# A change to a kernel

A Trainium2 kernel in raw Bass. Each change is traced through the code before it is run; then its result is given, and at the end why.

## The inputs

The reference program's inputs, by name, type and shape:

~~~text
x: float32 [2500, 512]
src: int32 [40000]
dst: int32 [40000]
edge_type_10: int32 [40000]
edge_weight: float32 [40000]
L0_gnn_Wq: float32 [2, 512, 512]
L0_gnn_bq: float32 [2, 512]
L0_gnn_Wk: float32 [2, 512, 512]
L0_gnn_bk: float32 [2, 512]
L0_gnn_Wv: float32 [2, 512, 512]
L0_gnn_bv: float32 [2, 512]
L0_gnn_Ws: float32 [2, 512, 512]
L0_gnn_bs: float32 [2, 512]
L0_gnn_W1: float32 [512, 1024]
L0_gnn_b1: float32 [1024]
L0_gnn_W2: float32 [1024, 512]
L0_gnn_b2: float32 [512]
L0_gnn_ln_g: float32 [512]
L0_gnn_ln_b: float32 [512]
~~~

## The kernel

This version passes the check below. Parts that the changes do not touch are left out, as marked.

~~~python
import concourse.bass as bass
from concourse import mybir
from contextlib import ExitStack
F32 = mybir.dt.float32
F32R = mybir.dt.float32r
U8 = mybir.dt.uint8
BF16 = mybir.dt.bfloat16
I32 = mybir.dt.int32
ALU = mybir.AluOpType
ACT = mybir.ActivationFunctionType
AX = mybir.AxisListType
P = 128
NODES, EDGES, C, HEADS, LAYERS = 2500, 40000, 512, 8, 2
HID = 2 * C
D = C // HEADS
KC = C // P
# ... lines 17 to 19 left out
TPS = 2
# ... lines 21 to 27 left out
STEPS = SCORE_STEPS
TILES = STEPS * TPS
CHUNKS = P // HEADS
CT = -(-FINE // CHUNKS)
SCORED = CT * CHUNKS
SLOTS = CT * P
HALF = 8
TAIL = SCORE_STEPS % HALF
BODY = 2 * HALF
USES = BODY + 1
HALVES = -(-STEPS // HALF)
LISTED = HALVES * HALF
MIXED = -(-STEPS // BODY)
LONE = BLOCKS + BLOCKS % 2
RING, V_RING = HALF, BODY
# ... lines 43 to 49 stand in the diff
XS = 4
LOCALS = 4
BIASES = 4
KEY_BIAS = slice(96, 98)
NONE = 255
# ... lines 55 to 57 left out
BIG = 1e30
PAD_DST = 1 << 20
EPS = 1e-5
assert TILES == FINE and LISTED * TPS <= SCORED and LONE // TPS <= STEPS // BODY
assert SCORED <= FINE_TABLE and SCORED == -(-SCORE_STEPS // HALF) * HALF * TPS
Q_BY = 5
assert all(-(-i * FINE_ROWS // BLOCKS) // TPS >= HALF * (i - 1) + Q_BY for i in range(1, BLOCKS))
class Shared:
    pass
class Phase:
    def __init__(self, nc, stack, tag):
        self.nc, self.stack, self.tag, self.sems = nc, stack, tag, []
    def sb(self, name, shape, dt=F32):
        return self.stack.enter_context(self.nc.sbuf_tensor(f"{self.tag}_{name}", shape, dt))
    def ps(self, name, shape):
        return self.stack.enter_context(self.nc.psum_tensor(f"{self.tag}_{name}", shape, F32))
    def sem(self, name):
        self.sems.append(self.nc.alloc_semaphore(f"{self.tag}_{name}"))
# ... lines 76 to 81 left out
    def link(ins):
        count[0] += 1
        ins.then_inc(sem, 1)
        eng.wait_ge(sem, count[0])
    return link
def eight_values(nc, engine, row, n, largest):
    return nc.values_load_multi_w_load_instructions(
        row[0:1, bass.ds(n, HALF)], engines=[engine], min_val=0, max_val=largest,
        skip_runtime_bounds_check_because="made on the chip as the number of a block, below BLOCKS for every step")[1]
def build_constants(nc, k):
    with ExitStack() as stack:
        ph = Phase(nc, stack, "const")
# ... lines 94 to 96 left out
        with nc.Block() as block:
            @block.gpsimd
            def _(pool):
                nc.gpsimd.iota(row_i[:], pattern=[[1, P]], base=0, channel_multiplier=0).then_inc(iotas_done, 1)
                nc.gpsimd.iota(col_i[:], pattern=[[0, 1]], base=0, channel_multiplier=1).then_inc(iotas_done, 1)
            @block.vector
            def _(dve):
# ... lines 104 to 107 left out
                nc.vector.tensor_copy(k.iota_row[:], row_i[:])
                link(nc.vector.tensor_copy(k.iota_col[:], col_i[:]))
                link(nc.vector.tensor_scalar(k.ident[:], k.iota_row[:], k.iota_col[:, 0:1], None, ALU.is_equal))
# ... lines 111 to 118 left out
def first_keys(nc, k):
    with ExitStack() as stack:
        ph = Phase(nc, stack, "keys0")
        KS = 4
        w_k = [ph.sb(f"w_k_{part}", [P, KC, C], F32R) for part in ("hi", "lo")]
# ... lines 124 to 129 left out
        flat_xt = lambda b, part: xt[:, b % XS, part].rearrange("p c n -> p (c n)")
# ... lines 131 to 140 left out
        first, size, begins, ends_at = (ph.sb(n, [P, BLOCKS]) for n in ("first", "size", "begins", "ends_at"))
# ... lines 142 to 145 left out
        before, sizes_before = ph.sb("before", [P, BLOCKS, BLOCKS]), ph.sb("sizes_before", [P, 2, BLOCKS, BLOCKS])
# ... lines 147 to 159 left out
        spare = 3 * SLOTS + 2
# ... lines 161 to 171 left out
        fresh, of_first, of_last = (marks[:, i * (SLOTS + 2):i * (SLOTS + 2) + n] for i, n in enumerate((SLOTS + 1, SLOTS, SLOTS)))
# ... lines 173 to 178 left out
        xt_ps = [ph.ps(f"xt_ps{i}", [P, C]) for i in range(2)]
        out_ps = [ph.ps(f"out_ps{i}", [P, C]) for i in range(2)]
# ... lines 181 to 191 left out
        dst_in, steps, counted, summed = (ph.sem(n) for n in ("dst_in", "steps", "counted", "summed"))
# ... lines 193 to 214 left out
        with nc.Block() as block:
            @block.sync
            def _(sp):
# ... lines 218 to 225 left out
                for b in range(BLOCKS):
# ... lines 227 to 247 left out
                    if b == BLOCKS - 2:
                        sp.wait_ge(fresh_known, 1)
                        sp.dma_start(k.fresh_d, fresh).then_inc(k.marks_out, 16)
# ... lines 251 to 261 left out
            def _(pool):
                pool.wait_ge(w_hi, 1)
                nc.gpsimd.tensor_tensor(k.wq[1][:], raw[:, 1], k.wq[0][:].bitcast(F32), ALU.subtract).then_inc(w_lo, 1)
                nc.gpsimd.memset(k.edge[:], 0.0).then_inc(edge_cleared, 1)
# ... lines 266 to 287 left out
            def _(pe):
                def turn(b):
# ... lines 290 to 346 left out
                for b in range(1, BLOCKS):
# ... lines 348 to 353 left out
                    if b == 1:
                        pe.wait_ge(counted, 1)
                        nc.tensor.matmul(small[:, 0:BLOCKS + 1], k.ones[:], count[:], start=True, stop=True).then_inc(summed, 1)
# ... lines 357 to 365 left out
            def _(act):
                def load_x(b):
                    act.dma_start(x[:, b % XS, :], k.x[b * P:(b + 1) * P, :]).then_inc(x_in[b % XS], 16)
                def high_part(b):
# ... lines 370 to 373 left out
                    nc.scalar.activation(flat_xt(b, 0), xt_ps[b % 2][:], ACT.Copy).then_inc(hi_ready, 1)
# ... lines 375 to 387 left out
                def spread_keys():
                    act.wait_ge(tables_taken, 1)
                    nc.scalar.copy(key8, by_chunk.unsqueeze(3).to_broadcast([P, CT, CHUNKS, HEADS])).then_inc(keys_ready, 1)
# ... lines 391 to 426 left out
            def _(dve):
# ... lines 428 to 430 left out
                def low_part(b):
                    dve.wait_ge(hi_ready, b + 1)
                    v.tensor_tensor(flat_xt(b, 1), xt_ps[b % 2][:], flat_xt(b, 0).bitcast(F32), ALU.subtract).then_inc(lo_ready, 1)
                def take_keys(b):
# ... lines 435 to 440 left out
                    v.tensor_tensor(k_out[:, u, :], out_ps[b % 2][:], bias_k[:], ALU.add).then_inc(out_done, 1)
# ... lines 442 to 453 left out
                def sizes():
                    dve.wait_ge(summed, 1)
# ... lines 456 to 572 left out
                def tile_numbers():
# ... lines 574 to 576 left out
                    dve.sem_inc(keys_known, 1)
# ... lines 578 to 603 left out
                def scale_starts():
                    v.tensor_scalar(fresh, starts, -BIG, None, ALU.mult).then_inc(fresh_known, 1)
# ... lines 606 to 689 left out
def gather_rows(nc, k, pool, table, rows, sources, index, held, first_index, wait_index, asked, arrived, rows_used, used, steps, begun=0):
# ... lines 691 to 696 left out
    def gather_half(half, turn, times, n_steps=HALF):
        wait_index(half, turn, times)
        for s in range(n_steps):
            pool.wait_ge(rows_used, used(half, turn, times, s))
            pool.sem_inc(asked, 1)
            slot = (HALF * turn + s) % ring
            for t in range(TPS):
                at = bass.IndirectOffsetOnAxis(ap=index[:, turn, s * TPS + t:s * TPS + t + 1], axis=0)
                nc.gpsimd.indirect_dma_start(rows[:, slot, t, :], None, table, at).then_inc(arrived[slot], 16)
    for turn in range(begun, turns if begun else 0):
        gather_half(turn, turn, 0)
    with pool.Fori(1 if begun else 0, halves // turns) as it:
        for turn in range(turns):
            gather_half(turns * it + turn, turn, it)
    for turn in range(halves % turns):
# ... lines 712 to 714 left out
def score(nc, k, layer):
    with ExitStack() as stack:
        ph = Phase(nc, stack, f"score{layer}")
# ... lines 718 to 725 left out
        if later:
            with ExitStack() as early:
                early.enter_context(nc.sbuf_tensor("score_pad", [P, BLOCKS * 2 * C - 2 * KC * C], F32))
                w_raw = early.enter_context(nc.sbuf_tensor("score_w_raw", [P, 2, KC, C], F32))
        q = ph.sb("q", [P, BLOCKS * 2 * C], F32R)
        hot = ph.sb("hot", [P, 2, PAIR], F32R)
# ... lines 732 to 755 left out
        with nc.Block() as block:
            @block.gpsimd
            def _(pool):
                gather_rows(nc, k, pool, k.k_d, rows, k.src_t[:], index, 1, first_index,
                            lambda half, turn, times: pool.wait_ge(index_ready, half + 1), asked, k.k_in, multiplied, lambda half, turn, times, s: HALF * half + s + 1, SCORE_STEPS)
# ... lines 761 to 768 left out
            def _(sp):
                def load_local(pair, slot):
                    sp.dma_start(local[:, slot, :], k.local_d[bass.ds(sp.snap(pair * PAIR), PAIR)].partition_broadcast(P)
                                 ).then_inc(local_in[slot], 16)
# ... lines 773 to 779 left out
                def store_skip(half, place):
                    node = first_node(place)
                    sp.wait_ge(skip_done, half + 1)
                    sp.dma_start(k.skip_d[layer][bass.ds(node, P), :], skip[:]).then_inc(skip_stored, 16)
# ... lines 784 to 805 left out
                def load_matrix(i):
                    sp.dma_start(w_raw[:, i], matrices[i][layer].rearrange("(c p) n -> p c n", p=P)).then_inc(w_raw_in[i], 16)
# ... lines 808 to 838 left out
            def _(pe):
                pe.sem_inc(q_ready, RING)
# ... lines 841 to 857 left out
                def body(it, sides):
                    for h in range(len(sides)):
# ... lines 860 to 862 left out
                        for s in range(HALF if len(sides) == 2 else TAIL):
# ... lines 864 to 866 left out
                            if s % HOT_STEPS == 0:
                                pe.wait_ge(hot_ready, PAIRS * half + s // HOT_STEPS + 1)
# ... lines 869 to 894 left out
            def _(dve):
                def multiply(step, s, times):
                    dve.wait_ge(k.k_in[s % RING], 16 * TPS * (gathered_before[s % RING] + times))
                    dve.wait_ge(q_ready, step)
                    dve.wait_ge(dve_summed, step)
                    nc.vector.tensor_tensor(prod[:, s % PRODS], q_ps[s % 2][:], rows[:, s % RING], ALU.mult
                                            ).then_inc(multiplied, 1)
                def add_up(n, step, s):
                    dve.wait_ge(multiplied, step)
                    nc.vector.tensor_reduce(
                        k.edge[:, bass.ds(n * TPS + 1, TPS), :],
                        prod[:, s % PRODS].rearrange("p t (h d) -> p t h d", d=D), AX.X, ALU.add
# ... lines 907 to 916 left out
                dve.sem_inc(index_ready, 1)
                dve.sem_inc(multiplied, RING)
                dve.sem_inc(dve_summed, PRODS + RING)
                dve.sem_inc(v_stored, 16)
                dve.sem_inc(v_done, 1)
                dve.sem_inc(skip_done, 1)
# ... lines 923 to 926 left out
                def body(it, sides, weights=False):
                    for h in range(len(sides)):
                        half = 2 * it + h
                        n = BODY * it + HALF * h
                        ends = len(sides) == 1
                        steps = TAIL if ends else HALF
                        step = None
                        for s in range(steps):
                            before, step = step, dve.snap(n + (s + RING + 1))
                            multiply(step, s, half + 1)
# ... lines 937 to 947 left out
                        add_up(n + steps - 1, step, steps - 1)
# ... lines 949 to 957 left out
            def _(act):
# ... lines 959 to 965 left out
                def one_hot(pair, part, slot, times):
                    act.wait_ge(local_in[part], 16 * times)
                    nc.scalar.activation(hot[:, slot, :], local[:, part, :], ACT.Square, bias=k.iota_col[:, 0:1], scale=-1.0
                                         ).then_inc(squared, 1)
                    act.wait_ge(squared, pair + 1)
                    nc.scalar.activation(hot[:, slot, :], hot[:, slot, :].bitcast(F32), ACT.Relu, bias=k.ones[:, 0:1], scale=-1.0
# ... lines 972 to 982 left out
                def body(it, sides, weights=False):
                    ends = len(sides) == 1
                    for s in range(TAIL if ends else BODY):
                        half = 2 * it + s // HALF
                        n = BODY * it + s
                        if s % HOT_STEPS == HOT_STEPS - 1 and not (ends and s >= TAIL - 2 * HOT_STEPS + 1):
                            ahead = s % HALF // HOT_STEPS + 2
# ... lines 990 to 1004 left out
def soften_collect(nc, k, layer):
    more = layer + 1 < LAYERS
    with ExitStack() as stack:
        ph = Phase(nc, stack, f"coll{layer}")
        ph.sb("rows_room", [P, V_RING, TPS, C])
        rows = k.v_ring
        seeds = [ph.sb(f"seeds{i}", [1, HEADS, CHUNKS]) for i in range(2)]
        carry = [ph.sb(f"carry{i}", [1, HEADS, CHUNKS]) for i in range(2)]
        carry_ch = [ph.sb(f"carry_ch{i}", [1, CHUNKS, HEADS]) for i in range(2)]
        carry_col = ph.sb("carry_col", [P, 2])
        TURNS = 2 * V_RING // HALF
# ... lines 1016 to 1032 stand in the diff
                raw = once.enter_context(nc.sbuf_tensor("coll_raw", [P, 2, KC // 2, C], F32))
                rows_raw = once.enter_context(nc.sbuf_tensor("coll_rows_raw", [BIASES, C], F32))
                rows_hi, rows_lo = (once.enter_context(nc.sbuf_tensor(f"coll_rows_{part}", [BIASES, C], F32R)) for part in ("hi", "lo"))
            xt = ph.sb("xt", [P, 2, 2, KC, P], F32R)
            x, skip = ph.sb("x", [P, C]), ph.sb("skip", [P, C])
            k_out = ph.sb("k_out", [P, 2, C])
            flat_xt = lambda u, part: xt[:, u, part].rearrange("p c n -> p (c n)")
            half_rows = lambda i: slice(i * KC // 2, (i + 1) * KC // 2)
            matrices, split_at = (k.Wk, k.Wq), (w_k, k.wq)
# ... lines 1042 to 1057 stand in the diff
        ends_ready, ends_turned = ph.sem("ends_ready"), ph.sem("ends_turned")
        carry_ready, carry_turned = ph.sem("carry_ready"), ph.sem("carry_turned")
        first_met, max_known, others_in = ph.sem("first_met"), ph.sem("max_known"), ph.sem("others_in")
        less_max, raised, back, steps = ph.sem("less_max"), ph.sem("raised"), ph.sem("back"), ph.sem("steps")
        e_known, cleared, fresh_in = ph.sem("e_known"), ph.sem("cleared"), ph.sem("fresh_in")
        gathered_before = [layer * -(-(STEPS - r) // V_RING) for r in range(V_RING)]
# ... lines 1064 to 1067 left out
        hot_ready, ev_dve, ev_act = ph.sem("hot_ready"), ph.sem("ev_dve"), ph.sem("ev_act")
        summed, added = ph.sem("summed"), ph.sem("added")
        e_taken, e_placed = ph.sem("e_taken"), ph.sem("e_placed")
        if more:
# ... lines 1072 to 1077 left out
        LOOPS = STEPS // BODY
        LAST_STEPS = STEPS % BODY
        READY = 2
        assert HALVES == 2 * LOOPS + 1 == BLOCKS - 1 + READY and LAST_STEPS < HALF and LAST_STEPS % HOT_STEPS == 0
        def steps_by(j, lone):
            pure = (j + 1) * (TILES - lone) // (BLOCKS * TPS)
            return pure + next(n for n in range(lone // TPS + 1) if n == lone // TPS or BODY * n - n >= pure)
        assert all(steps_by(j, lone) <= HALF * (j + READY) for j in range(BLOCKS - 1) for lone in range(0, LONE + 1, TPS))
        assert all(BODY * (j // 2) < HALF * (j + READY) for j in range(BLOCKS))
        scores = k.edge[:, 1:SCORED + 1, :].rearrange("p (c g) h -> p g c h", g=CT)
# ... lines 1088 to 1097 left out
        with nc.Block() as block:
            @block.gpsimd
            def _(pool):
                gather_rows(nc, k, pool, k.v_d, rows, k.step_src[:], index, TURNS - 1, first_index,
                            lambda half, turn, times: pool.wait_ge(index_in[turn], 16 * (times + 1)), asked, k.v_in, ev_dve,
                            lambda half, turn, times, s: 2 * USES * times + uses_before(turn) + s + 2 - turn % 2, STEPS, 1)
            @block.sync
            def _(sp):
                n = HALF * TPS
                sp.wait_ge(k.marks_out, 16 * 3)
                sp.dma_start(fresh[:, 0:SLOTS + 1], k.fresh_d).then_inc(fresh_in, 16)
                for i in range(2):
                    sp.dma_start(others[i][:], k.others_d[i]).then_inc(others_in, 16)
                def load(half, turn):
                    sp.dma_start(index[:, turn, :], k.step_src[:, bass.ds(half * n, n)]).then_inc(index_in[turn], 16)
                def load_when_free(half, turn, times=None):
                    count = USES + uses_before(turn - (TURNS - 1))
                    sp.wait_ge(ev_dve, count if times is None else 2 * USES * times + count)
                    load(half, turn % TURNS)
                def load_raw(m, i):
                    w = matrices[m][layer + 1].rearrange("(c p) n -> p c n", p=P)
# ... lines 1119 to 1121 left out
                def load_skip(j):
                    node = first_node(j)
                    wait_from(sp, x_ready, j)
                    sp.dma_start(skip[:], k.skip_d[layer][bass.ds(node, P), :]).then_inc(skip_in, 16)
# ... lines 1126 to 1134 left out
                def blocks_in(half, turn, times=None):
                    if times is not None:
                        load_when_free(half + (TURNS - 1), turn + TURNS - 1, times)
                    elif half + TURNS - 1 < HALVES:
                        load_when_free(half + TURNS - 1, half + TURNS - 1)
                    store_xt(half - (READY + 1), (turn + READY + 1) % 2)
                    if times is not None or half >= READY + 2:
                        store_k(half - (READY + 2), (turn + READY) % 2)
                    load_skip(half - (READY - 1))
                for turn in range(TURNS - 1):
                    sp.sem_inc(index_in[turn], 16)
                sp.wait_ge(first_index, 1)
                load(TURNS - 1, TURNS - 1)
                if not more:
                    with sp.Fori(1, HALVES // TURNS) as it:
                        for turn in range(TURNS):
                            load_when_free(TURNS * it + turn, turn, it)
                    for half in range(HALVES // TURNS * TURNS, HALVES):
                        load_when_free(half, half)
                else:
# ... lines 1155 to 1157 left out
                    for i, b in enumerate(bias_rows):
                        sp.dma_start(rows_raw[i:i + 1, :], b[layer + 1:layer + 2, :]).then_inc(rows_in, 16)
# ... lines 1160 to 1163 left out
                    for i in range(BIASES):
                        for part, at in ((rows_hi, 32 * i), (rows_lo, 32 * i + 1)):
                            sp.dma_start(k.bias[at:at + 1, :].bitcast(F32), part[i:i + 1, :].bitcast(F32)).then_inc(rows_put, 16)
# ... lines 1167 to 1172 left out
                    with sp.Fori(1, 4) as it:
                        for turn in range(4):
                            blocks_in(4 * it + turn, turn, it)
# ... lines 1176 to 1186 left out
            def _(pe):
                for n, piece in enumerate(PIECES):
                    pe.wait_ge(sorted_out, n + 1)
                    for g in piece:
                        last = nc.tensor.matmul(big[:, g * P:(g + 1) * P], fwd[:, g * P:(g + 1) * P], k.ident[:], is_transpose=True,
# ... lines 1192 to 1194 left out
                nc.tensor.matmul(small[0:1, 0:P], fwd[:, SLOTS - 1:SLOTS], k.ident[:], start=True, stop=True)
                nc.tensor.matmul(small[0:1, P:2 * P], bwd[:, 0:1], k.ident[:], start=True, stop=True).then_inc(ends_turned, 1)
# ... lines 1197 to 1202 left out
                for n in range(QUARTS + 1):
                    if n < QUARTS:
                        at = slice(n * QUART * P, min((n + 1) * QUART, CT) * P)
                        pe.wait_ge(max_known, n + 1)
                        nc.tensor.matmul(big[:, at], minus_ident[:], bwd[:, at], start=False, stop=True, skip_group_check=True).then_inc(less_max, 1)
                    if n > 0:
# ... lines 1209 to 1212 left out
                        for i in range(g, min(g + QUART, CT)):
                            last = nc.tensor.transpose(back_bank(n - 1)[:, (i - g) * P:(i - g + 1) * P], bwd[:, i * P:(i + 1) * P], k.ident[:])
                        last.then_inc(back, 1)
                def turn(j):
                    pe.wait_ge(x_ready, j + 1)
                    pe.wait_ge(lo_ready, j + 1)
                    for c in range(KC):
                        last = nc.tensor.transpose(xt_ps[:, c * P:(c + 1) * P], x[:, c * P:(c + 1) * P], k.ident[:])
                    last.then_inc(x_turned, 1)
                def key_product(j, u, items):
                    for i in items:
# ... lines 1224 to 1227 left out
                        last = side_product(nc, out_ps[u], xt[:, u], w_k, k.bias[KEY_BIAS, :], k.ones[KEY_BIAS, :].bitcast(F32R), c, m)
                        if i == SIDE - 1:
                            last.then_inc(product, 1)
                def body(it, turns, products, n_steps=BODY):
                    for s in range(n_steps):
                        h = s // HALF
                        if s % HOT_STEPS == 0:
                            pe.wait_ge(hot_ready, BODY // HOT_STEPS * it + s // HOT_STEPS + 1)
# ... lines 1236 to 1252 stand in the diff
                        if products[h]:
                            each = 2 if n_steps == BODY else -(-SIDE // n_steps)
                            key_product(2 * it + h - (READY + 1), (h + READY + 1) % 2,
                                        range(each * (s % HALF), min(each * (s % HALF) + each, SIDE)))
                        if turns[h] and s % HALF == 5:
                            turn(2 * it + h - READY)
                if not more:
                    with pe.Fori(0, LOOPS) as it:
                        body(it, (False, False), (False, False))
                    body(LOOPS, (False,), (False,), LAST_STEPS)
                else:
# ... lines 1264 to 1266 left out
                    with pe.Fori(3, LOOPS) as it:
                        body(it, (True, True), (True, True))
                    body(LOOPS, (True,), (True,), LAST_STEPS)
                    key_product(BLOCKS - 2, 0, range(SIDE))
                    turn(BLOCKS - 1)
                    key_product(BLOCKS - 1, 1, range(SIDE))
            @block.vector
            def _(dve):
                dve.sem_inc(ev_dve, USES)
                link = chain(dve, steps)
                v = nc.vector
                scan = lambda out, flags, data, first: v.tensor_tensor_scan(out, flags, data, first, ALU.add, ALU.max)
                before, after = fresh[:, 0:SLOTS], fresh[:, 1:SLOTS + 1]
                by_tile = fwd[:].rearrange("p (g c h) -> p g c h", g=CT, h=HEADS)
# ... lines 1281 to 1284 left out
                first = -BIG
                for n, piece in enumerate(PIECES):
                    at = slice(piece[0] * P, (piece[-1] + 1) * P)
                    dve.wait_ge(turned, n + 1)
                    link(scan(fwd[:, at], before[:, at], big[:, at], first))
                    first = fwd[:, at.stop - 1:at.stop]
                scan(flip(bwd), flip(after), flip(fwd), -BIG).then_inc(ends_ready, 1)
# ... lines 1292 to 1298 left out
                last_f = small[0:1, 0:P].rearrange("p (c h) -> p h c", h=HEADS)
                first_b = small[0:1, P:2 * P].rearrange("p (c h) -> p h c", h=HEADS)
# ... lines 1301 to 1311 left out
                for n in range(QUARTS + 1):
                    if n < QUARTS:
                        at = quarters[n]
                        v.scalar_tensor_tensor(bwd[:, at], others[0][:, at], carry_col[:, 0:1], bwd[:, at], ALU.add, ALU.max
                                               ).then_inc(first_met, 1)
                    if 0 < n <= QUARTS:
                        at = quarters[n - 1]
                        dve.wait_ge(first_met, n)
                        v.scalar_tensor_tensor(bwd[:, at], others[1][:, at], carry_col[:, 1:2], bwd[:, at], ALU.add, ALU.max
                                               ).then_inc(max_known, 1)
                def one_hot(pair, slot):
                    n = HOT_STEPS * TPS
                    nc.vector.tensor_tensor(hot[:, slot], iota_ps.unsqueeze(1).to_broadcast([P, n, P]),
                                            local_now[:, bass.ds(pair * n, n)].unsqueeze(2).to_broadcast([P, n, P]),
                                            ALU.is_equal).then_inc(hot_ready, 1)
                def place_e(half, u):
                    dve.wait_ge(e_taken, half + 1)
                    nc.vector.tensor_copy(e_ps[:, u], e_now[:, u]).then_inc(e_placed, 1)
                def weigh(n, s, times, half):
                    if s % HALF == 0:
                        dve.wait_ge(e_placed, half + 1)
                    dve.wait_ge(k.v_in[s % V_RING], 16 * TPS * (gathered_before[s % V_RING] + times))
                    nc.vector.tensor_tensor(
                        ev[:, s % EVS, :, 0:C].rearrange("p t (h d) -> p t h d", d=D),
                        rows[:, s % V_RING].rearrange("p t (h d) -> p t h d", d=D),
                        e_ps[:, s // HALF, s % HALF * TPS:(s % HALF + 1) * TPS, :].unsqueeze(3).to_broadcast([P, TPS, HEADS, D]),
                        ALU.mult).then_inc(ev_dve, 2 if s == 0 else 1)
# ... lines 1339 to 1348 stand in the diff
                    v.tensor_tensor(lo, raw[:, i], hi.bitcast(F32), ALU.subtract).then_inc(w_lo, 1)
                def rows_low():
                    dve.wait_ge(rows_high, 1)
                    v.tensor_tensor(rows_lo[:], rows_raw[:], rows_hi[:].bitcast(F32), ALU.subtract).then_inc(rows_split, 1)
                def assemble(j, own, part):
                    sums_at, total = (block_sums(own)[:, at] for at in (slice(0, C), slice(C, AGG)))
                    if part == 0:
# ... lines 1356 to 1358 left out
                    elif part == 1:
                        dve.wait_ge(x_steps, 3 * j + 2)
                        wait_from(dve, x_turned, j)
                        v.tensor_tensor(x[:].rearrange("p (h d) -> p h d", h=HEADS), sums_at.rearrange("p (h d) -> p h d", h=HEADS),
                                        inv[:].unsqueeze(2).to_broadcast([P, HEADS, D]), ALU.mult).then_inc(x_steps, 1)
                    else:
                        dve.wait_ge(x_steps, 3 * j + 3)
                        dve.wait_ge(skip_in, 16 * (j + 1))
                        v.tensor_tensor(x[:], x[:], skip[:], ALU.add).then_inc(x_ready, 1)
                def low_part(j, u):
# ... lines 1369 to 1375 stand in the diff
                one_hot(0, 0)
# ... lines 1377 to 1384 stand in the diff
                    last = n_steps < BODY
# ... lines 1386 to 1393 stand in the diff
                            add(it, 0, owners[0])
                            add(it, 1, dve.value_load(k.mixed_block[0:1, bass.ds(it, 1)], min_val=0, max_val=BLOCKS - 1))
                        else:
                            add(it, s + 1, owners[at])
# ... lines 1398 to 1404 stand in the diff
                        if weights and s == 6:
                            rows_low()
# ... lines 1407 to 1413 stand in the diff
                                assemble(j, own, at - 1)
                            if at == 7 or s == n_steps - 1:
                                low_part(j, (h + READY) % 2)
                if not more:
                    with dve.Fori(0, LOOPS) as it:
                        body(it, (False, False), False)
                    body(LOOPS, (False,), False, LAST_STEPS)
                else:
                    body(0, (False, False), True)
                    body(1, (True, True), False)
                    with dve.Fori(2, LOOPS) as it:
# ... lines 1425 to 1431 stand in the diff
                    low_part(j, 1)
            @block.scalar
            def _(act):
                act.sem_inc(ev_act, USES)
                nc.scalar.activation(k.work[:], k.ones[:, 0:1].to_broadcast([P, BLOCKS * AGG]), ACT.Copy, scale=0.0
                                     ).then_inc(cleared, 1)
                for n in range(QUARTS + 1):
                    if n < QUARTS:
                        at = slice(n * QUART * P, min((n + 1) * QUART, CT) * P)
                        act.wait_ge(less_max, n + 1)
                        nc.scalar.activation(bwd[:, at], big[:, at], ACT.Exp, scale=float(D) ** -0.5).then_inc(raised, 1)
                    if n > 0:
# ... lines 1444 to 1446 left out
                        nc.scalar.activation(scores[:, g:g + m],
                                             back_bank(n - 1)[:, 0:m * P].rearrange("p (g c h) -> p g c h", g=m, h=HEADS),
# ... lines 1449 to 1453 left out
                def take_e(u, i, entry):
                    ins = nc.scalar.copy(e_now[:, u, i * TPS:(i + 1) * TPS, :], k.edge[:, bass.ds(entry, TPS), :])
                    if i == HALF - 1:
                        ins.then_inc(e_taken, 1)
                def take_two(entry, other):
                    for i, at in enumerate((entry, other)):
                        nc.scalar.copy(e_now[:, 0, i:i + 1, :], k.edge[:, bass.ds(at, 1), :])
# ... lines 1461 to 1466 left out
                def high_part(j, u, stored):
# ... lines 1468 to 1470 left out
                    nc.scalar.activation(flat_xt(u, 0), xt_ps, ACT.Copy).then_inc(hi_ready, 1)
                def take_k(j, u, stored):
                    act.wait_ge(product, j + 1)
                    wait_from(act, k_stored[u], stored)
                    nc.scalar.activation(k_out[:, u, :], out_ps[u], ACT.Copy).then_inc(k_taken, 1)
                def body(it, highs, takes, weights, n_steps=BODY):
                    last = n_steps < BODY
                    for s in range(n_steps):
                        h, at = s // HALF, s % HALF
# ... lines 1480 to 1490 stand in the diff
                                if h == 1 and i == 0:
                                    take_two(next_entries[0], other_entry(it + 1))
                                else:
                                    take_e(1 - h, i, next_entries[i])
# ... lines 1495 to 1508 left out
                if not more:
                    with act.Fori(0, LOOPS) as it:
                        body(it, none, none, False)
                    body(LOOPS, none, none, False, LAST_STEPS)
                else:
# ... lines 1514 to 1516 left out
                    with act.Fori(3, LOOPS) as it:
                        body(it, (True, True), (True, True), False)
                    body(LOOPS, (True,), (True,), False, LAST_STEPS)
# ... lines 1520 to 1526 left out
        if layer == 0:
            ph.give_back()
def finish(nc, k):
# ... lines 1530 to 1533 left out
    with ExitStack() as stack:
        ph = Phase(nc, stack, "mlp")
        w1 = [ph.sb(f"w1{part}", [P, KC, HID], F32R) for part in ("hi", "lo")]
        w2 = [ph.sb(f"w2{part}", [P, FC, C], F32R) for part in ("hi", "lo")]
# ... lines 1538 to 1546 left out
        inv = ph.sb("inv", [P, GB, HEADS])
# ... lines 1548 to 1553 left out
        with ExitStack() as early:
            raw_t = early.enter_context(nc.sbuf_tensor("mlp_raw", [P, PIECES, KC, C], F32))
# ... lines 1556 to 1561 left out
        split = [[part[:, :, i * C:(i + 1) * C] for part in w1] for i in range(2)]
        split += [[part[:, i * KC:(i + 1) * KC, :] for part in w2] for i in range(2)]
# ... lines 1564 to 1574 left out
        with nc.Block() as block:
            @block.sync
            def _(sp):
# ... lines 1578 to 1616 left out
            def _(pool):
# ... lines 1618 to 1646 left out
            def _(dve):
# ... lines 1648 to 1659 left out
                def first_norms(g):
# ... lines 1661 to 1673 left out
                    dve.sem_inc(skip_free, 1)
# ... lines 1675 to 1729 left out
                def last_norms(pair):
# ... lines 1731 to 1744 left out
                    if pair[1] % GB == GB - 1:
                        dve.sem_inc(enc_free, 1)
# ... lines 1747 to 1778 left out
            def _(act):
# ... lines 1780 to 1824 left out
            def _(pe):
                def turn(g, i):
# ... lines 1827 to 1881 left out
def graph_attention(nc, x, src, dst, Wq, bq, Wk, bk, Wv, bv, Ws, bs, W1, b1, W2, b2, ln_g, ln_b, out):
# ... lines 1883 to 1892 left out
    with ExitStack() as stack:
        ph = Phase(nc, stack, "all")
        k.ident, k.iota_row, k.ones = (ph.sb(n, [P, P]) for n in ("ident", "iota_row", "ones"))
# ... lines 1896 to 1898 left out
        with ExitStack() as graph:
# ... lines 1900 to 1910 left out
            k.v_in = [gr.sem(f"v_in{i}") for i in range(V_RING)]
            k.marks_out = gr.sem("marks_out")
            k.edge = gr.sb("edge", [P, SCORED + 2, HEADS])
# ... lines 1914 to 1946 left out
~~~

## The check

Each version is built for the chip and then run in the instruction-level simulator with its race detector on. The run must end, and the outputs must be finite and agree with the reference within bounds. A version can fail by a data race, a semaphore race, a deadlock, NaN or inf, wrong values, a read of memory that it has not written, or a refusal by the build. The simulator fills memory that was never written with NaN and refuses most reads of bytes that still belong to an earlier tile.

## Change 1, to the kernel above

~~~diff
--- before.py
+++ after.py
@@ -43,7 +43,8 @@
 EARLY = HALF
 assert EARLY * TPS * C == 2 * 2 * KC * C
 PRODS = 2
-EVS = 4
+EV_SLOTS, WEIGH_AHEAD = (4, 8), (3, 6)
+SUM_BANK, SUM_TURNS = (3, 0), ((4, 4, 3, 3, 3), (6, 6, 5))
 HOT_STEPS, HOTS = 2, 4
 PAIR = HOT_STEPS * SE
 AGG = C + HEADS
@@ -1016,17 +1017,24 @@
         index = ph.sb("index", [P, TURNS, HALF * TPS], I32)
         with ExitStack() as early:
             others = [early.enter_context(nc.sbuf_tensor(f"coll{layer}_others{i}", [P, SLOTS], BF16)) for i in range(2)]
+            if not more:
+                fresh, fwd = (early.enter_context(nc.sbuf_tensor(f"coll{layer}_{n}", [P, w], dt))
+                              for n, w, dt in (("fresh", SLOTS + 2, BF16), ("fwd", SLOTS, F32)))
+        EVS, AHEAD = EV_SLOTS[layer], WEIGH_AHEAD[layer]
+        assert BODY % EVS == 0 and AHEAD < EVS
         hot = ph.sb("hot", [P, HOTS, HOT_STEPS * TPS, P])
         ev = ph.sb("ev", [P, EVS, TPS, AGG])
         e_now = ph.sb("e_now", [P, 2, HALF * TPS, HEADS])
-        assert HOTS * HOT_STEPS * TPS * P + EVS * TPS * AGG + 2 * HALF * TPS * HEADS >= 2 * SLOTS
+        assert HOTS * HOT_STEPS * TPS * P + EVS * TPS * AGG + 2 * HALF * TPS * HEADS >= (2 if more else 3) * SLOTS + 1
         local_now = ph.sb("local_now", [P, TILES])
         order_up = ph.sb("order_up", [1, BLOCKS], I32)
         inv = ph.sb("inv", [P, HEADS])
         minus_ident = ph.sb("minus_ident", [P, P])
         with ExitStack() as early:
-            fresh, fwd, bwd = (early.enter_context(nc.sbuf_tensor(f"coll{layer}_{n}", [P, w], dt))
-                               for n, w, dt in (("fresh", SLOTS + 2, BF16), ("fwd", SLOTS, F32), ("bwd", SLOTS, F32)))
+            if more:
+                fresh, fwd = (early.enter_context(nc.sbuf_tensor(f"coll{layer}_{n}", [P, w], dt))
+                              for n, w, dt in (("fresh", SLOTS + 2, BF16), ("fwd", SLOTS, F32)))
+            bwd = early.enter_context(nc.sbuf_tensor(f"coll{layer}_bwd", [P, SLOTS], F32))
         if more:
             w_k = [ph.sb(f"w_k_{part}", [P, KC, C], F32R) for part in ("hi", "lo")]
             with ExitStack() as once:
@@ -1042,16 +1050,22 @@
             bias_rows = (k.bq, k.bv, k.bs, k.bk)
         banks = ph.ps("banks", [P, 8, 512])
         flat_banks = banks[:].rearrange("p b n -> p (b n)")
+        base = SUM_BANK[layer] * 512
         big, small, cols = flat_banks[:, 0:6 * 512], banks[:, 6, 0:2 * P], banks[:, 6, 2 * P:2 * P + 2]
-        n_sums = 2 if more else 3
-        sums = [banks[:, 2 * i:2 * i + 2, 0:AGG // 2] for i in range(n_sums)]
-        sum_slots = [u % n_sums for u in range(USES)]
-        def uses_since(u):
-            return next(d for d in range(1, USES + 1) if sum_slots[(u - d) % USES] == sum_slots[u])
+        sum_at = lambda slot: base + 2 * HALF * TPS * HEADS + slot * AGG
+        sum_slots = [slot for turn in SUM_TURNS[layer] for slot in range(turn)]
+        REUSE = min(SUM_TURNS[layer])
+        assert len(sum_slots) == USES
+        assert all(sum_slots[u] != sum_slots[(u - d) % USES] for u in range(USES) for d in range(1, REUSE))
+        assert sum_at(max(sum_slots) + 1) <= 8 * 512 - P
+        def sum_parts(slot):
+            first = sum_at(slot)
+            edge = (first // 512 + 1) * 512 - first
+            return ((first, 0, edge), (first + edge, edge, AGG - edge))
         def uses_before(half):
             return USES * (half // 2) + half % 2 * (HALF + 1)
-        out_ps, xt_ps = [banks[:, 4, :], banks[:, 5, :]], banks[:, 6, :]
-        e_ps = banks[:, 7, 0:2 * HALF * TPS * HEADS].rearrange("p (u t h) -> p u t h", u=2, h=HEADS)
+        out_ps, xt_ps = [banks[:, 0, :], banks[:, 1, :]], banks[:, 2, :]
+        e_ps = flat_banks[:, base:base + 2 * HALF * TPS * HEADS].rearrange("p (u t h) -> p u t h", u=2, h=HEADS)
         iota_ps = banks[:, 7, 512 - P:512]
         sorted_out, turned, minus_known = ph.sem("sorted_out"), ph.sem("turned"), ph.sem("minus_known")
         PIECES = (range(0, 8), range(8, CT))
@@ -1236,17 +1250,12 @@
                         step = pe.snap(USES * it + (s + 2 + USES))
                         pe.wait_ge(ev_dve, step)
                         pe.wait_ge(ev_act, step)
+                        pe.wait_ge(added, step)
                         for t in range(TPS):
                             u = t if s == 0 else s + 1
-                            if s == 0 or t == 0:
-                                if s > 0 and uses_since(u) == n_sums:
-                                    pe.wait_ge(added, step)
-                                else:
-                                    pe.wait_ge(added, USES * it + (u + 1 + USES + n_sums - uses_since(u)))
                             m = hot[:, s // HOT_STEPS % HOTS, (s % HOT_STEPS) * TPS + t, :]
-                            for part in range(2):
-                                last = nc.tensor.matmul(sums[sum_slots[u]][:, part, :], m,
-                                                        ev[:, s % EVS, t, part * AGG // 2:(part + 1) * AGG // 2],
+                            for into, at, n in sum_parts(sum_slots[u]):
+                                last = nc.tensor.matmul(flat_banks[:, into:into + n], m, ev[:, s % EVS, t, at:at + n],
                                                         start=s == 0 or t == 0, stop=s == 0 or t == TPS - 1)
                             if s == 0 or t == TPS - 1:
                                 last.then_inc(summed, 1)
@@ -1339,10 +1348,11 @@
                 def block_sums(node_block):
                     return k.work[:, bass.ds(node_block * AGG, AGG)]
                 def add(it, u, own):
-                    at = block_sums(own).rearrange("p (b n) -> p b n", b=2)
+                    at = block_sums(own)
+                    new = sum_at(sum_slots[u])
                     dve.wait_ge(summed, USES * it + (u + EVS + 1))
-                    dve.wait_ge(added, USES * it + (u + USES + n_sums))
-                    nc.vector.tensor_tensor(at, at, sums[sum_slots[u]], ALU.add).then_inc(added, 1)
+                    dve.wait_ge(added, USES * it + (u + USES + REUSE))
+                    nc.vector.tensor_tensor(at, at, flat_banks[:, new:new + AGG], ALU.add).then_inc(added, 1)
                 def weight_low(m, i):
                     dve.wait_ge(w_hi, 2 * m + i + 1)
                     hi, lo = (part[:, half_rows(i)] for part in split_at[m])
@@ -1369,7 +1379,7 @@
                     dve.wait_ge(hi_ready, j + 1)
                     v.tensor_tensor(flat_xt(u, 1), xt_ps, flat_xt(u, 0).bitcast(F32), ALU.subtract).then_inc(lo_ready, 1)
                 dve.sem_inc(summed, EVS)
-                dve.sem_inc(added, USES + n_sums)
+                dve.sem_inc(added, USES + REUSE)
                 if more:
                     dve.sem_inc(lo_ready, 1)
                 link(v.tensor_copy(iota_ps, k.iota_row[:]))
@@ -1377,8 +1387,8 @@
                 one_hot(1, 1)
                 dve.wait_ge(cleared, 1)
                 place_e(0, 0)
-                weigh(0, 0, 1, 0)
-                weigh(1, 1, 1, 0)
+                for n in range(AHEAD):
+                    weigh(n, n, 1, 0)
                 for pair in range(2, HOTS - 1):
                     one_hot(pair, pair)
                 def body(it, blocks, weights, n_steps=BODY):
@@ -1386,8 +1396,8 @@
                     for s in range(n_steps):
                         n = BODY * it + s
                         h, at = s // HALF, s % HALF
-                        if not (last and s >= n_steps - 2):
-                            weigh(n + 2, (s + 2) % BODY, it + (s + 2) // V_RING + 1, 2 * it + (s + 2) // HALF)
+                        if not (last and s >= n_steps - AHEAD):
+                            weigh(n + AHEAD, (s + AHEAD) % BODY, it + (s + AHEAD) // V_RING + 1, 2 * it + (s + AHEAD) // HALF)
                         if at == 0:
                             owners = eight_values(nc, mybir.EngineType.DVE, k.block_row, n, BLOCKS - 1)
                         if s == 0:
@@ -1398,7 +1408,7 @@
                         pair = s // HOT_STEPS
                         if s % HOT_STEPS == HOT_STEPS - 1 and not (last and pair + HOTS - 1 >= n_steps // HOT_STEPS):
                             one_hot(BODY // HOT_STEPS * it + pair + HOTS - 1, (pair + HOTS - 1) % HOTS)
-                        if at == 5 and not last:
+                        if at == HALF - AHEAD - 1 and not last:
                             place_e(2 * it + h + 1, 1 - h)
                         if weights and at in (2, 4):
                             weight_low(h, at // 2 - 1)
@@ -1407,7 +1417,7 @@
                         if blocks[h]:
                             j = 2 * it + h - READY
                             if at == 1:
-                                dve.wait_ge(added, USES * it + (uses_before(h) + USES + n_sums))
+                                dve.wait_ge(added, USES * it + (uses_before(h) + USES + REUSE))
                                 own = node_block(dve, j)
                                 assemble(j, own, 0)
                             if at in (2, 3):
@@ -1425,7 +1435,7 @@
                         body(it, (True, True), False)
                     body(LOOPS, (True,), False, LAST_STEPS)
                     j = BLOCKS - 1
-                    dve.wait_ge(added, USES * LOOPS + LAST_STEPS + 1 + USES + n_sums)
+                    dve.wait_ge(added, USES * LOOPS + LAST_STEPS + 1 + USES + REUSE)
                     own = node_block(dve, j)
                     for part in range(3):
                         assemble(j, own, part)
@@ -1480,11 +1490,13 @@
                         half = 2 * it + h
                         if at == 0:
                             act.wait_ge(e_taken, half + 1)
-                        act.wait_ge(summed, USES * it + (s + EVS - 2 if s >= EVS else s + EVS - 3))
+                        act.wait_ge(summed, USES * it + (s + 2 if s >= EVS else s + 1))
                         nc.scalar.activation(ev[:, s % EVS, :, C:AGG], e_now[:, h, at * TPS:(at + 1) * TPS, :], ACT.Copy
                                              ).then_inc(ev_act, 2 if s == 0 else 1)
                         if at == 1 and not last:
                             wait_from(act, e_placed, half)
+                            if EVS > HALF // 2:
+                                act.wait_ge(ev_act, USES * it + (USES + uses_before(h)))
                             next_entries = entries(half + 1)
                         if 1 <= at <= 4 and not last:
                             for i in (2 * at - 2, 2 * at - 1):
~~~

### Trace

1. The hunks in order.
- Constants: `EVS = 4` becomes `EV_SLOTS, WEIGH_AHEAD = (4, 8), (3, 6)`; `SUM_BANK` and `SUM_TURNS` are new.
- SBUF: in layer 1 `fresh` and `fwd` move under `hot`/`ev`/`e_now`; `bwd` stays behind `minus_ident`.
- PSUM: sums are packed 520 columns apart after `e_ps`; `out_ps` and `xt_ps` move to banks 0, 1 and 2.
- PE: one wait on `added` per step, and matmuls split at a bank edge.
- DVE: `add`, the seed of `added`, AHEAD weighs before the loop, and the step of `place_e`.
- ACT: the `summed` wait is rewritten, and a wait on `ev_act` is added for EVS 8.

2. Sizes. 20 blocks give HALVES 21 and LOOPS 10. The line defining FINE is left out. Twenty blocks need at most 332 tiles, giving STEPS 166 and LAST_STEPS 6. CT is 21 and SLOTS 2688, which fits SCORED 336.

3. Space. The asserted words are 2048 + 4160 + 256 = 6464 ≥ 5377 in layer 0, and 2048 + 8320 + 256 = 10624 ≥ 8065 in layer 1. Layer 1's tail was 25856 + 26884 = 52740 bytes. It becomes 42496 + 10752 = 53248 bytes, 508 more. The total cannot be formed from the printed lines.

4. Can `hot` or `ev` overwrite `fwd` while it is read in layer 1? PE reads `fwd[:, SLOTS - 1:SLOTS]` before `ends_turned`. DVE's scan of `fwd` completes at `ends_ready`, and PE's turn of the ends follows it. DVE builds the carry from `small` before the `first_met` loop, with its waits left out. `one_hot(0, 0)` comes after that loop and after `link(v.tensor_copy(iota_ps, ...))`. ACT writes `ev` only after the exponentials, which need `less_max` and so `max_known`. The printed chain closes this.

5. PSUM addresses. Layer 0 has base 1536, `e_ps` 1536–1791, and sums at 1792, 2312, 2832 and 3352, ending at 3872 ≤ 3968. The parts are 256+264, 248+272, 240+280 and 232+288. Layer 1 sums run 256, 776, 1296, 1816, 2336, 2856 and end at 3376. Each matmul stays in one bank and is under 512 columns.

6. Does a start flag destroy a neighbour's sum? Slots 0 and 1 share bank 4 in layer 0. For s > 0, t=0 starts both parts and t=1 accumulates both, before any other slot starts. For s=0 each slot starts and stops in one matmul per part. The two parts lie in different banks. The Trainium skill's PSUM page says `first_mm` clears bits of the whole bank, not data, so a finished neighbour survives.

7. Slot reuse. `(4,4,3,3,3)` and `(6,6,5)` both total 17 = USES; minimum distances are 3 and 5. `added` is seeded with 17+REUSE. `pe.wait_ge(added, step)` has step = 17·it+s+19, so for u=s+1 it requires U+1−REUSE finished adds. At s=5, it=0, layer 0, it requires 24−20 = 4, uses 0 to 3; slot 2, last used by use 2, is free. At s=0 the wait covers u=0 and u=1.

8. `ev` reuse. Layer 0 weighs step n+3 into the slot of n−1; the preceding `add` waited for `summed` of step n−1. Layer 1 weighs n+6 into the slot of n−2, also covered. `summed` is seeded with EVS. At s=9, EVS 8, step 1 finishes at 8+3=11=s+2. At s=2 of a later trip, step 10 of the preceding trip finishes at 17·it+3=s+1. ACT's new thresholds match.

9. Does the end overrun? In layer 1, trip 9 weighs steps 160 to 165 at s=10..15. The tail skips every weigh because s ≥ 6−6 always holds. Layer 0 weighs steps 160 to 162 in trip 9 and 163 to 165 in the tail. No gather beyond 165 is awaited.

10. `place_e` runs at 4 in layer 0, before the first weigh of the next half at 5. It runs at 1 in layer 1, before the weigh at 2. It waits for ACT's `take_e` at step 4. In layer 1 that step needs only `summed` of a step eight earlier, already passed. In layer 0 it needs step s−4, also passed. The placement of `high_part` is left out, but PE step 5, which precedes `turn`, already needs ACT's step 5. No cycle appears.

11. `e_now` reuse by ACT. `act.wait_ge(ev_act, USES * it + (USES + uses_before(h)))` counts 17·it+17 for h=0 and nine more for h=1, exactly ACT's preceding half. DVE's read is covered by `e_placed`.

12. Early PSUM tenants. `big` covers banks 0 to 5, now under `e_ps`. `place_e(0, 0)` waits for `e_taken`, produced after ACT's exponentials and score copies on its in-order queue. PE's sums wait for weigh and ACT. The overlay is ordered.

13. Bank sharing. With REUSE 3, PE may write slot 1 (1 cut at 2560, banks 4 and 5) while DVE reads slot 0 (banks 3 and 4). DVE's `e_ps` reads share bank 3 with slot 0, and in layer 0 `iota_ps` shares bank 7 with slot 3. Nothing orders these pairs, though their bytes are disjoint. The Trainium skill's PSUM page calls simultaneous access of two engines to one bank and quadrant a collision error on the chip. The old layout kept sums in banks of their own. Byte overlap is absent in these pairs; whether the detector works by bank is not settled by the printed lines.

14. Operand rules. `add` has one SBUF and one PSUM input, and writes fp32 to SBUF. Its contiguous PSUM read crosses a bank, where only a matmul output is limited to one. `e_ps` writes are fp32. Nothing illegal is seen.

15. Weighing. Counts, slots, overlays and the tail all close at exact values. The only open hazard is step 13, possible on overlapping schedules and dependent on bank-level detection. The riskiest new access by bytes is the layer 0 weigh into the slot of n−1, closed by `dve.wait_ge(summed, USES * it + (u + EVS + 1))`. The forecast is a pass, with a bank conflict as the main alternative.

Verdict before the run: it passes the check (chance of passing: 62 in 100).

### Result

The version failed with a data race.

~~~text
PsumBankConflict: PSUM bank conflict (core 0): PE WRITE(coll0_banks) and the earlier DVE READ(coll0_banks) both use PSUM bank 3, partitions 0-31, and nothing orders them: the earlier instruction is DVE instruction #644 and engine PE is only synchronized with DVE instructions through #640.
Prior Instruction I-6738 : DVE TensorTensor wait:S[graph_v_in3]>=32 out=[dt.float32@coll0_ev_set+3120:[[4160, 128], [520, 2], [1, 512]]] in=[dt.float32@v_ring0_set+3072:[[16384, 128], [1, 1024]], dt.float32@coll0_banks_set+1584:[[4096, 128], [1, 16], [0, 64]]] op=AluOpType.mult  update:S[coll0_ev_dve]++1
Current Instruction I-5913 :  PE Matmult wait:S[coll0_added]>=19 out=[dt.float32@coll0_banks_set+1792:[[4096, 128], [1, 256]]] in=[dt.float32@coll0_ev_set:[[4160, 128], [1, 256]], dt.float32@coll0_hot_set:[[2048, 128], [1, 128]]] start_tensor_calc=True stop_tensor_calc=True tile_size=(128, 128) tile_position=(0, 0) 
~~~

## Trying a fix

Step 13 found this. The message's DVE instruction is a weigh reading `e_ps` at 1584; PE's matmul writes slot 0 at 1792, both in bank 3. Packed neighbours in `add` share banks too, so this repair supplies separate bank pairs and `added` waits fitting fewer slots.

~~~diff
--- before.py
+++ after.py
@@ -45,5 +45,5 @@
 PRODS = 2
 EV_SLOTS, WEIGH_AHEAD = (4, 8), (3, 6)
-SUM_BANK, SUM_TURNS = (3, 0), ((4, 4, 3, 3, 3), (6, 6, 5))
+SUMS = (2, 3)
 HOT_STEPS, HOTS = 2, 4
 PAIR = HOT_STEPS * SE
@@ -1051,20 +1051,14 @@
         banks = ph.ps("banks", [P, 8, 512])
         flat_banks = banks[:].rearrange("p b n -> p (b n)")
-        base = SUM_BANK[layer] * 512
         big, small, cols = flat_banks[:, 0:6 * 512], banks[:, 6, 0:2 * P], banks[:, 6, 2 * P:2 * P + 2]
-        sum_at = lambda slot: base + 2 * HALF * TPS * HEADS + slot * AGG
-        sum_slots = [slot for turn in SUM_TURNS[layer] for slot in range(turn)]
-        REUSE = min(SUM_TURNS[layer])
-        assert len(sum_slots) == USES
-        assert all(sum_slots[u] != sum_slots[(u - d) % USES] for u in range(USES) for d in range(1, REUSE))
-        assert sum_at(max(sum_slots) + 1) <= 8 * 512 - P
-        def sum_parts(slot):
-            first = sum_at(slot)
-            edge = (first // 512 + 1) * 512 - first
-            return ((first, 0, edge), (first + edge, edge, AGG - edge))
+        REUSE = SUMS[layer]
+        sums = [banks[:, 2 * i:2 * i + 2, 0:AGG // 2] for i in range(REUSE)]
+        sum_slots = [u % REUSE for u in range(USES)]
+        def uses_since(u):
+            return next(d for d in range(1, USES + 1) if sum_slots[(u - d) % USES] == sum_slots[u])
         def uses_before(half):
             return USES * (half // 2) + half % 2 * (HALF + 1)
-        out_ps, xt_ps = [banks[:, 0, :], banks[:, 1, :]], banks[:, 2, :]
-        e_ps = flat_banks[:, base:base + 2 * HALF * TPS * HEADS].rearrange("p (u t h) -> p u t h", u=2, h=HEADS)
+        out_ps, xt_ps = [banks[:, 4, :], banks[:, 5, :]], banks[:, 6, :]
+        e_ps = banks[:, 7, 0:2 * HALF * TPS * HEADS].rearrange("p (u t h) -> p u t h", u=2, h=HEADS)
         iota_ps = banks[:, 7, 512 - P:512]
         sorted_out, turned, minus_known = ph.sem("sorted_out"), ph.sem("turned"), ph.sem("minus_known")
@@ -1251,10 +1245,15 @@
                         pe.wait_ge(ev_dve, step)
                         pe.wait_ge(ev_act, step)
-                        pe.wait_ge(added, step)
                         for t in range(TPS):
                             u = t if s == 0 else s + 1
+                            if s == 0 or t == 0:
+                                if s > 0 and uses_since(u) == REUSE:
+                                    pe.wait_ge(added, step)
+                                else:
+                                    pe.wait_ge(added, USES * it + (u + 1 + USES + REUSE - uses_since(u)))
                             m = hot[:, s // HOT_STEPS % HOTS, (s % HOT_STEPS) * TPS + t, :]
-                            for into, at, n in sum_parts(sum_slots[u]):
-                                last = nc.tensor.matmul(flat_banks[:, into:into + n], m, ev[:, s % EVS, t, at:at + n],
+                            for part in range(2):
+                                last = nc.tensor.matmul(sums[sum_slots[u]][:, part, :], m,
+                                                        ev[:, s % EVS, t, part * AGG // 2:(part + 1) * AGG // 2],
                                                         start=s == 0 or t == 0, stop=s == 0 or t == TPS - 1)
                             if s == 0 or t == TPS - 1:
@@ -1349,9 +1348,8 @@
                     return k.work[:, bass.ds(node_block * AGG, AGG)]
                 def add(it, u, own):
-                    at = block_sums(own)
-                    new = sum_at(sum_slots[u])
+                    at = block_sums(own).rearrange("p (b n) -> p b n", b=2)
                     dve.wait_ge(summed, USES * it + (u + EVS + 1))
                     dve.wait_ge(added, USES * it + (u + USES + REUSE))
-                    nc.vector.tensor_tensor(at, at, flat_banks[:, new:new + AGG], ALU.add).then_inc(added, 1)
+                    nc.vector.tensor_tensor(at, at, sums[sum_slots[u]], ALU.add).then_inc(added, 1)
                 def weight_low(m, i):
                     dve.wait_ge(w_hi, 2 * m + i + 1)
~~~

Sums take banks 0 to 3, or 0 to 5 in layer 1; `e_ps` and `iota_ps` share bank 7, which only DVE uses during the steps. With two slots, seventeen uses meet at distance 1, so each use waits by its own distance. `EV_SLOTS`, `WEIGH_AHEAD` and the SBUF overlay stay. The remaining risk is a second fault in layer 1's deeper ring or overlaid `fwd`, which this failure came too early to test. Chance of passing: 85 in 100.

The patched version passed the check.

The run confirms that sums in bank pairs, apart from `e_ps` and `iota_ps`, pass; it was not run on a chip. The feared second fault in layer 1 did not appear. The patch cures the fault. It gives up the packed sums and their smallest reuse distances of 3 and 5: the slots return to two and three, and the older waits on `added` with them. The deeper weighing and the SBUF overlay remain. No hunk was tested alone.

## Why change 1 failed

The deciding rule is on the Trainium skill's PSUM page: two engines on one bank and quadrant must be ordered, whichever bytes they touch. Before the change the layout did this work. Sum slots held banks 0–3 in layer 0 and 0–5 in layer 1, and `e_ps` sat in bank 7, so a weigh's read of `e_ps` and a matmul's write of a sum needed no wait between them for the sake of a bank.

On a chip an overlap raises `PSUM_COLLISION` and mostly corrupts the read, per that page. Not run.

The trace in hindsight. Step 13 found the pair: "DVE's `e_ps` reads share bank 3 with slot 0", and "Nothing orders these pairs". It then called the detector's grain unsettled, although the rule it had just cited goes by bank and quadrant, not by byte. Step 15 discounted the hazard as "possible on overlapping schedules".

The check asks for an order. At step 0 `pe.wait_ge(ev_dve, step)` asks for 19: the seed of 17 and the 2 of weigh 0 supply it, while weigh 3 comes later. The wait for 19 on `added` is already met by its seed, 17 + 3 = 20. Neither wait orders that pair, and the message puts PE's knowledge of DVE at #640, before the weigh at #644.

Step 13 stated the other sharings correctly: slots 0 and 1 both touch bank 4, and `iota_ps` sits in bank 7 with slot 3. The patched version has neither, since each slot owns two whole banks. In it, as in the kernel before the change, `e_ps` and `iota_ps` share bank 7 with each other, and the printed lines touch both from DVE alone.

Steps 5 to 7 count correctly, but bytes and slot reuse cannot close a bank question.

To carry over. When a change packs PSUM tiles across bank edges, list the accesses to each bank and quadrant and demand an order, direct or through other waits, between every two from different engines, even where bytes are disjoint. A pair found unordered there is the failure itself, not a residual risk.
